# A change to a kernel

A Trainium2 kernel in raw Bass. Each change is traced through the code before it is run; then its result is given, and at the end why.

## The inputs

From the reference program:

~~~python
kernel_name = 'mk_seq_preln_d1_jaxref_r4_864439'
_drawn_inputs = setup_inputs
def setup_inputs(seed: int=0):
    np.random.seed(seed)
    _w = jnp.asarray
    def _L0_attn_setup():
        import jax, jax.numpy as jnp
        import numpy as np
        EPS = 1e-08
        def elu_feature_map(x):
            return jax.nn.elu(x) + 1.0
        key = jax.random.key(seed)
        ks = jax.random.split(key, 5)
        B, S, D = (2, 1024, 256)
        scale = 1.0 / np.sqrt(D).astype(np.float32)
        x = jax.random.normal(ks[0], (B, S, D), dtype=jnp.float32)
        Wq = jax.random.normal(ks[1], (D, D), dtype=jnp.float32) * scale
        Wk = jax.random.normal(ks[2], (D, D), dtype=jnp.float32) * scale
        Wv = jax.random.normal(ks[3], (D, D), dtype=jnp.float32) * scale
        Wo = jax.random.normal(ks[4], (D, D), dtype=jnp.float32) * scale
        return {'x': x, 'Wq': Wq, 'Wk': Wk, 'Wv': Wv, 'Wo': Wo}
    _L0_attn_in = _L0_attn_setup()
    def _L0_ffn_setup():
        import jax, jax.numpy as jnp
        import numpy as np
        E, H, I = (8, 256, 128)
        NG, TKG, TOPK = (4, 2, 4)
        SCALE = 2.5
        def _mlp(x, wg, wu, wd):
            return jax.nn.silu(x @ wg) * (x @ wu) @ wd
        key = jax.random.key(seed)
        ks = jax.random.split(key, 8)
        s = 0.02
        return {'hidden_states': jax.random.normal(ks[0], (32, 64, H), jnp.float32), 'gate_w': jax.random.normal(ks[1], (E, H), jnp.float32) * np.float32(np.sqrt(2.0 / H)), 'correction_bias': jnp.zeros((E,), jnp.float32), 'Wg': jax.random.normal(ks[2], (E, H, I), jnp.float32) * s, 'Wu': jax.random.normal(ks[3], (E, H, I), jnp.float32) * s, 'Wd': jax.random.normal(ks[4], (E, I, H), jnp.float32) * s, 'Wg_s': jax.random.normal(ks[5], (H, I), jnp.float32) * s, 'Wu_s': jax.random.normal(ks[6], (H, I), jnp.float32) * s, 'Wd_s': jax.random.normal(ks[7], (I, H), jnp.float32) * s}
    _L0_ffn_in = _L0_ffn_setup()
    _d = {'L0_attn_x': _L0_attn_in['x'], 'L0_attn_Wq': _L0_attn_in['Wq'], 'L0_attn_Wk': _L0_attn_in['Wk'], 'L0_attn_Wv': _L0_attn_in['Wv'], 'L0_attn_Wo': _L0_attn_in['Wo'], 'L0_ffn_gate_w': _L0_ffn_in['gate_w'], 'L0_ffn_correction_bias': _L0_ffn_in['correction_bias'], 'L0_ffn_Wg': _L0_ffn_in['Wg'], 'L0_ffn_Wu': _L0_ffn_in['Wu'], 'L0_ffn_Wd': _L0_ffn_in['Wd'], 'L0_ffn_Wg_s': _L0_ffn_in['Wg_s'], 'L0_ffn_Wu_s': _L0_ffn_in['Wu_s'], 'L0_ffn_Wd_s': _L0_ffn_in['Wd_s']}
    _x0 = _d['L0_attn_x']
    _d['L0_attn_x'] = jax.random.normal(jax.random.fold_in(jax.random.key(seed), 1), (16, 512, 256), dtype=_x0.dtype)
    del _x0
    return _d
def setup_inputs(seed=0):
    import zlib
    import numpy as np
    out = dict(_drawn_inputs(seed))
    spreads = {'L0_ffn_correction_bias': (0.0, 0.8)}
    factors = {'L0_attn_Wq': 4.311,
     'L0_ffn_gate_w': 4.889,
     'L0_ffn_Wg': 3.602,
     'L0_ffn_Wu': 3.56,
     'L0_ffn_Wd': 3.563,
     'L0_ffn_Wg_s': 4.876,
     'L0_ffn_Wu_s': 4.775,
     'L0_ffn_Wd_s': 4.799}
    for name, (base, spread) in spreads.items():
        noise = np.random.default_rng([zlib.crc32(name.encode()), seed]).standard_normal(out[name].shape)
        drawn = base * np.exp(spread * noise) if base else spread * noise
        out[name] = jnp.asarray(drawn.astype(out[name].dtype))
    for name, factor in factors.items():
        out[name] = (out[name] * factor).astype(out[name].dtype)
    return out
~~~

## The kernel

This version passes the check below. Parts that the changes do not touch are left out, as marked.

~~~python
import concourse.bass as bass
from concourse import mybir
from contextlib import ExitStack
import numpy as np
B, S, D = 16, 512, 256
H, DH = 16, 16
E, FF = 8, 128
GROUPS, TOP_GROUPS, TOP_K = 4, 2, 4
ROUTE_SCALE = 2.5
LN_EPS, ATT_EPS, ROUTE_EPS = 1e-5, 1e-8, 1e-20
P = 128
# ... lines 12 to 44 stand in the diff
def linear_attention_moe(nc, x, w_qkvo, w_gate_up, w_down, w_router, bias, consts, out):
    f32, f32r = mybir.dt.float32, mybir.dt.float32r
    ALU, ACT, AX = mybir.AluOpType, mybir.ActivationFunctionType, mybir.AxisListType
    ctx = ExitStack()
    with ctx:
        def sb(name, shape, dt=f32):
            return ctx.enter_context(nc.sbuf_tensor(name, shape, dt))
        def ps(name, shape):
            return ctx.enter_context(nc.psum_tensor(name, shape, f32))
        def sem(name):
            return ctx.enter_context(nc.semaphore(name))
        wa_hi, wa_lo = (sb(f"wa_{n}", [P, KC, 4 * D], f32r) for n in ("hi", "lo"))
        wg_hi, wg_lo = (sb(f"wg_{n}", [P, SLOTS, 2, KC, FF], f32r) for n in ("hi", "lo"))
        wd_hi, wd_lo = (sb(f"wd_{n}", [P, SLOTS, D], f32r) for n in ("hi", "lo"))
        wr_parts = sb("wr_parts", [P, KC, 2, E], f32r)
        wr_raw = sb("wr_raw", [P, KC, E])
        bias_sb = sb("bias_sb", [P, E])
# ... lines 62 to 102 stand in the diff
        w_rec = sb("w_rec", [P, SUBS])
# ... lines 104 to 113 stand in the diff
        x_v = x.rearrange("b (s p) d -> b p s d", p=P)
        out_v = out.rearrange("b (s p) d -> b p s d", p=P)
        staged = [sem(f"staged{i}") for i in range(2)]
# ... lines 117 to 123 stand in the diff
        turn_hi = sem("turn_hi")
        exp_done = sem("exp_done")
        relu_done = sem("relu_done")
# ... lines 127 to 134 stand in the diff
        cw_ready = sem("cw_ready")
        cw_stored = sem("cw_stored")
        cw_loaded = [sem(f"cw_loaded{i}") for i in range(CW)]
        cw_used = sem("cw_used")
# ... lines 139 to 145 left out
        chain_a, chain_e = sem("chain_a"), sem("chain_e")
        def wait(eng, s, value):
            if isinstance(value, int) and value <= 0:
                return
            eng.wait_ge(s, value)
        def wait_filled(eng, b, part):
            eng.wait_ge(filled, USES * b + USE[part] + 1)
        def wait_drained(eng, b, *parts, fill=None):
            need = [0, 0]
            for part in parts:
                n = USE[part]
                need[n % 2] = max(need[n % 2], n // 2 + 1)
            if fill:
                n = USE[fill]
                need[n % 2] = max(need[n % 2], n // 2)
            for j in range(2):
                if need[j] or (fill and USE[fill] % 2 == j):
                    wait(eng, drained[j], USES // 2 * b + need[j])
# ... lines 164 to 169 stand in the diff
                step(SCHEDULE, k * 2 + 1, k, 1)
                step(SCHEDULE, k * 2 + 2, k + 1, 0)
            step(EXPERTS, B - 1, (B - 1) // 2, 1)
        PIECES = []
# ... lines 174 to 181 left out
        for s in range(0, SLOTS, 4):
            n = min(4, SLOTS - s)
            PIECES.append((w_down[:, s * D:(s + n) * D], n * D,
# ... lines 185 to 190 stand in the diff
            def load_x(b):
                sp.dma_start(x_in[:, :, :], x_v[b] if isinstance(b, int) else
                             x_v[bass.ds(b, 1)].rearrange("a p s d -> p (a s) d")).then_inc(x_loaded, 16)
# ... lines 194 to 196 left out
            sp.dma_start(wr_raw[:, :, :], w_router).then_inc(small_in, 16)
            for n, (src, cols, _, _) in enumerate(PIECES):
                if n >= 2:
                    sp.wait_ge(split_lo, n - 1)
# ... lines 201 to 208 stand in the diff
                        load_cw(b, parity, i + CW)
                    elif name == "ln2_stats":
                        wait_drained(sp, a, ("wo", 1))
                        next_x(a)
                    elif name == "weights_turn":
                        wait_drained(sp, a, ("weights_turn", 0))
                        sp.dma_start(cw_dram[pa].rearrange("e (s p) -> (e s) p", p=P), cw_t[:, :])\
                            .then_inc(cw_stored, 16)
                    elif name == "result":
                        sp.wait_ge(y_drained, 2 * b + 2)
                        sp.dma_start(out_v[b] if isinstance(b, int) else
                                     out_v[bass.ds(b, 1)].rearrange("a p s d -> p (a s) d"),
                                     x_mid[parity][:, :, :]).then_inc(out_sent[parity], 16)
            def next_x(a):
                load_x((a + 1) % B)
            def load_cw(b, parity, e):
# ... lines 225 to 227 left out
                sp.dma_start(cw_all[:, e % CW, :], cw_dram[parity, e].partition_broadcast(P))\
                    .then_inc(cw_loaded[e % CW], 16)
            run(step, sp)
            sp.wait_ge(out_sent[0], 16 * (B // 2))
            sp.wait_ge(out_sent[1], 16 * (B // 2))
# ... lines 233 to 243 stand in the diff
                    if e == 0:
                        act.wait_ge(g_drained, 2 * SLOTS * b + 2)
                    else:
                        act.wait_ge(cw_used, E * b + e)
# ... lines 248 to 255 stand in the diff
                        nc.scalar.activation(et[:, i % ET, :], g_bank[2 * i % GB][:, :], ACT.Tanh,
                                             scale=0.5).then_inc(tanh_done, 1)
                    elif name == "split":
# ... lines 259 to 281 stand in the diff
                        nc.scalar.activation(expo[:, n % 2, :], expo[:, n % 2, :], ACT.Exp, scale=-1.0)\
# ... lines 283 to 286 left out
                    elif name == "q_split":
                        wait_drained(act, a, ("q", i))
                        for j in range(2):
                            nc.scalar.activation(q_hi[:, i, j, :], qf[:, i, :], ACT.Copy,
                                                 scale=cst[:, C_EO + j:C_EO + j + 1]).then_inc(q_hi_done, 1)
                    elif name == "k_turn":
                        wait_filled(act, a, part)
# ... lines 294 to 299 stand in the diff
                            .then_inc(expn_done, 1)
                    elif name == "weights_turn":
                        wait_filled(act, a, part)
                        wait(act, cw_stored, 16 * a)
                        nc.scalar.activation(cw_t[:, :], bank_of(part)[0:E * SUBS, 0:P], ACT.Copy)\
                            .then_inc(drained[USE[part] % 2], 1)
# ... lines 306 to 312 stand in the diff
                    if e == 0:
                        return
                    r = (e - 1) % CW
                    pool.wait_ge(cw_loaded[r], 16 * (E // CW * b + (e - 1) // CW + 1))
                    pool.wait_ge(g_drained, 2 * SLOTS * b + 2 * e + 2)
                    nc.gpsimd.tensor_tensor(et[:, e % ET, :], et[:, e % ET, :], cw_all[:, r, :], ALU.mult)\
                        .then_inc(cw_used, 1)
                def h_low(e):
                    pool.wait_ge(h_hi_done, SLOTS * b + e + 1)
                    nc.gpsimd.tensor_tensor(h_lo[:, e % HR, :], et[:, e % ET, :],
                                            h_hi[:, e % HR, :].bitcast(f32), ALU.subtract)\
                        .then_inc(h_lo_done, 1)
                for name, i in parts:
                    if name == "up":
# ... lines 327 to 355 stand in the diff
                    m0, m1, v0, v1 = (stats[:, :, j] for j in (1, 4, 2, 5))
                    nc.vector.tensor_tensor(m_sum[:, :], m0, m1, ALU.add)
                    nc.vector.tensor_tensor(m_dif[:, :], m0, m1, ALU.subtract)
                    link(nc.vector.tensor_tensor(v_sum[:, :], v0, v1, ALU.add))
                    nc.vector.tensor_scalar(mean[:, :], m_sum[:, :], 0.5, None, ALU.mult)
                    nc.vector.scalar_tensor_tensor(m_dif[:, :], m_dif[:, :], 0.25, m_dif[:, :],
                                                   ALU.mult, ALU.mult)
# ... lines 363 to 369 stand in the diff
                                                       rstd[:, s:s + 1], ALU.subtract, ALU.mult)
                    last.then_inc(norm_ready, 1)
                def beaten(values, n, cmp, eq, before, rank):
# ... lines 373 to 376 left out
                    link(nc.vector.tensor_tensor(cmp[:, :, :, 1, :], eq[:, :, :, :],
                                                 before.unsqueeze(1).broadcast_to([P, SUBS, n, n]),
                                                 ALU.mult))
# ... lines 380 to 387 stand in the diff
                                                       g_bank[2 * i % GB][:, :], ALU.add, ALU.mult)\
# ... lines 389 to 395 left out
                    elif name == "result":
                        dve.wait_ge(down_done, SLOTS * b + SLOTS)
                        for j in range(2):
                            xm = x_mid[parity][:, 2 * j:2 * j + 2, :]
# ... lines 400 to 417 stand in the diff
                    elif name in ("k", "q"):
                        n = 2 * i + (name == "q")
                        dve.wait_ge(exp_done, 4 * a + n + 1)
                        dst = kf if name == "k" else qf
# ... lines 422 to 428 left out
                    elif name == "q_split":
                        for j in range(2):
                            dve.wait_ge(q_hi_done, 4 * a + 2 * i + j + 1)
                            nc.vector.scalar_tensor_tensor(q_lo[:, i, j, :], qf[:, i, :],
                                                           cst[:, C_EO + j:C_EO + j + 1],
                                                           q_hi[:, i, j, :].bitcast(f32),
                                                           ALU.mult, ALU.subtract).then_inc(q_lo_done, 1)
# ... lines 436 to 467 stand in the diff
                            wait(dve, out_sent[pa], 16 * half_of(b, half, parity))
                        nc.vector.tensor_tensor(x_mid[pa][:, 2 * i:2 * i + 2, :],
# ... lines 470 to 478 left out
                    elif name == "route":
# ... lines 480 to 497 left out
                        link(nc.vector.reciprocal(w_rec[:, :], w_sum[:, :]))
                        nc.vector.scalar_tensor_tensor(cw[:, :, :].rearrange("p e s -> p s e"), w_sel[:, :, :],
# ... lines 500 to 507 stand in the diff
        @block.tensor
        def _(pe):
# ... lines 510 to 517 left out
            WA, WG, WD = (wa_hi, wa_lo), (wg_hi, wg_lo), (wd_hi, wd_lo)
            AT = (at_hi, at_lo)
            ALL = slice(None)
            def step(parts, b, half, parity):
                a, pa = b + 1, 1 - parity
                XT, XA = (xt_hi[parity], xt_lo[parity]), (xt_hi[pa], xt_lo[pa])
                for name, i in parts:
                    part = (name, i)
                    if name in BANKED:
                        bk = bank_of(part)
# ... lines 528 to 534 stand in the diff
                        for kc in range(KC):
                            last = product(g_bank[n % GB][:, :], cols(WG, ALL, i, n % 2, kc, ALL),
                                           cols(XT, ALL, kc, ALL), kc == 0, kc == KC - 1)
                        last.then_inc(g_filled, 1)
                    elif name == "down":
# ... lines 540 to 544 left out
                        for s in range(SUBS):
                            last = product(y_bank[s // 2][:, s % 2, :],
                                           (h_hi[:, i % HR, s * P:(s + 1) * P], h_lo[:, i % HR, s * P:(s + 1) * P]),
# ... lines 548 to 561 stand in the diff
                                                       norm[:, s, (i % 2) * P:(i % 2 + 1) * P], ident)
                        last.then_inc(filled, 1)
                    elif name in ("v", "wo"):
                        if name == "v":
                            wait_drained(pe, a, ("turn", 0), ("turn", 1), fill=part)
# ... lines 567 to 573 stand in the diff
                            for kc in range(KC):
                                last = product(bk[:, j * D:(j + 1) * D], cols(AT, ALL, kc, slice(s * P, (s + 1) * P)),
# ... lines 576 to 584 left out
                    elif name == "k_turn":
                        wait_drained(pe, a, ("k", i), fill=part)
                        for c in range(SUBS - 1):
                            last = nc.tensor.transpose(bk[:, c * P:(c + 1) * P], kf[:, i, c * P:(c + 1) * P], ident)
                        last.then_inc(filled, 1)
# ... lines 590 to 597 stand in the diff
                        wait_drained(pe, a, fill=part)
# ... lines 599 to 601 left out
                        for j in range(2):
                            cs = slice((c0 + j) * P, (c0 + j + 1) * P)
                            last = product(bk[:, j * 2 * P:(j + 1) * 2 * P].rearrange("p (h q) -> p h q", h=2),
                                           (k_hi[rows, m, cs], k_lo[rows, m, cs]),
# ... lines 606 to 633 stand in the diff
                            ss = slice(s * P, (s + 1) * P)
                            dst = bk[:, s * 2 * E:(s + 1) * 2 * E]
                            for kc in range(KC):
# ... lines 637 to 639 left out
                                last = nc.tensor.matmul(dst[:, 0:E], XA[1][:, kc, ss], wr_parts[:, kc, 0, :],
                                                        start=False, stop=(kc == KC - 1), skip_group_check=True)
                        last.then_inc(filled, 1)
                    elif name == "weights_turn":
                        wait_drained(pe, a, fill=part)
                        pe.wait_ge(cw_ready, a + 1)
# ... lines 646 to 671 stand in the diff
    from concourse.bass_utils import run_bass_kernel_spmd
    g = {k.removeprefix("L0_"): np.asarray(v) for k, v in inputs.items()}
    qkvo = np.concatenate([g["attn_" + n].T for n in ("Wq", "Wk", "Wv", "Wo")], axis=1)
    gate = np.concatenate([g["ffn_Wg_s"][None], g["ffn_Wg"]])
    up = np.concatenate([g["ffn_Wu_s"][None], g["ffn_Wu"]])
    down = np.concatenate([g["ffn_Wd_s"][None], g["ffn_Wd"]])
# ... lines 678 to 697 left out
~~~

## The check

Each version is built for the chip and then run in the instruction-level simulator with its race detector on. The run must end, and the outputs must be finite and agree with the reference within bounds. A version can fail by a data race, a semaphore race, a deadlock, NaN or inf, wrong values, a read of memory that it has not written, or a refusal by the build. The simulator fills memory that was never written with NaN and refuses most reads of bytes that still belong to an earlier tile.

## Change 1, to the kernel above

~~~diff
--- before.py
+++ after.py
@@ -12,33 +12,49 @@
 SUBS = S // P
 KC = D // P
 MH = P // DH
-VW = DH + 1
+PAIRS = H // 2
 PER_G = E // GROUPS
 SLOTS = E + 1
 ET, HR, CW, SM, GB = 3, 3, 4, 8, 3
-def score_parts(m, half):
-    out = [("state", m * SUBS + c) for c in (2 * half, 2 * half + 1) if c]
-    return out + [("scores", 4 * (2 * m + half) + g) for g in range(4)]
-def value_parts(m, half):
-    return [("values", 2 * m + half)]
+def scores(j, g):
+    return [("scores", 4 * j + g)]
+def values(j, g):
+    return [("values", 4 * j + g)]
+def states(m):
+    return [("state", m * SUBS + c) for c in range(1, SUBS)]
+def scores_and_values(j, between):
+    out = []
+    for g in range(4):
+        out += scores(j, g) + values(j - 1, g)
+        out += between.get(g, [])
+    return out
 SCHEDULE = (
-    [("ln1_stats", 0), ("gate", 0), ("up", 0), ("ln1_apply", 0), ("split", 0), ("gate", 1), ("up", 1),
-     ("turn", 0), ("turn", 1), ("split", 1), ("down", 0), ("gate", 2),
-     ("v", 0), ("k", 0), ("v", 1), ("q", 0), ("k_split", 0), ("up", 2), ("k_turn", 0),
-     ("q_split", 0), ("k", 1), ("split", 2), ("q", 1), ("down", 1), ("k_split", 1), ("q_split", 1), ("k_turn", 1)]
-    + score_parts(0, 0) + [("gate", 3)] + value_parts(0, 0) + [("up", 3)]
-    + score_parts(0, 1) + [("down", 2), ("split", 3)] + value_parts(0, 1) + [("gate", 4)]
-    + score_parts(1, 0) + [("up", 4)] + value_parts(1, 0) + [("split", 4), ("down", 3)]
-    + score_parts(1, 1) + [("gate", 5)] + value_parts(1, 1) + [("up", 5), ("down", 4), ("split", 5), ("gate", 6)]
-    + [("turn", 2), ("turn", 3), ("up", 6), ("down", 5), ("wo", 0), ("wo", 1), ("split", 6), ("ln2_stats", 0),
-       ("gate", 7), ("up", 7), ("ln2_apply", 0), ("split", 7), ("down", 6),
-       ("turn", 4), ("turn", 5), ("gate", 8), ("router", 0), ("up", 8), ("route", 0), ("split", 8),
-       ("down", 7), ("down", 8), ("weights_turn", 0), ("result", 0)]
+    [("gate", 0), ("up", 0), ("turn", 0), ("turn", 1), ("split", 0), ("gate", 1),
+     ("k", 0), ("q", 0), ("up", 1), ("k", 1), ("q", 1), ("k_split", 0), ("q_split", 0), ("split", 1),
+     ("down", 0), ("v", 0), ("v", 1), ("k_split", 1), ("q_split", 1), ("gate", 2),
+     ("k_turn", 0), ("k_turn", 1), ("cum", 0), ("cum", 1), ("up", 2)]
+    + states(0) + scores(0, 0) + scores(0, 1) + [("split", 2), ("down", 1)] + scores(0, 2) + scores(0, 3)
+    + [("gate", 3)]
+    + scores_and_values(1, {1: [("den_turn", 0)], 2: [("up", 3)], 3: [("den_turn", 1)]})
+    + [("inter", 0), ("split", 3), ("down", 2)]
+    + scores(2, 0) + scores(2, 1) + [("gate", 4)]
+    + scores(2, 2) + values(1, 0) + values(1, 1) + scores(2, 3) + values(1, 2) + values(1, 3)
+    + [("inter", 1), ("up", 4)] + states(1) + [("down", 3), ("split", 4)]
+    + scores_and_values(3, {0: [("spread", 0)], 1: [("gate", 5)], 3: [("up", 5)]})
+    + [("inter", 2), ("split", 5), ("down", 4)]
+    + values(3, 0) + values(3, 1) + values(3, 2) + values(3, 3)
+    + [("inter", 3), ("gate", 6), ("spread", 1), ("up", 6), ("split", 6), ("down", 5),
+       ("wo", 0), ("wo", 1), ("ln2_stats", 0),
+       ("gate", 7), ("up", 7), ("ln2_apply", 0), ("down", 6), ("split", 7),
+       ("turn", 2), ("turn", 3), ("ln1_stats", 0), ("ln1_apply", 0), ("gate", 8), ("router", 0), ("up", 8),
+       ("route", 0), ("down", 7), ("split", 8), ("down", 8), ("weights_turn", 0), ("result", 0)]
 )
 EXPERT_PARTS = ("gate", "up", "split", "down", "result")
+FIRST_NORM = [("ln1_stats", 0), ("ln1_apply", 0)]
 ATTENTION = [x for x in SCHEDULE if x[0] not in EXPERT_PARTS]
 EXPERTS = [x for x in SCHEDULE if x[0] in EXPERT_PARTS]
-BANKED = ("turn", "v", "k", "q", "k_turn", "state", "scores", "wo", "router", "weights_turn")
+BANKED = ("turn", "v", "k", "q", "k_turn", "state", "scores", "den_turn", "spread", "wo", "router",
+          "weights_turn")
 USE = {x: n for n, x in enumerate(x for x in SCHEDULE if x[0] in BANKED)}
 USES = len(USE)
 assert USES % 2 == 0
@@ -62,41 +78,46 @@
         cst = sb("cst", [P, CONST_COLS])
         ident = cst[:, C_IDENT:C_IDENT + P]
         causal = cst[:, C_CAUSAL:C_CAUSAL + P]
-        block_mask = cst[:, C_BLOCK:C_BLOCK + MH * VW]
+        block_mask = cst[:, C_BLOCK:C_BLOCK + P]
+        one = cst[:, C_ONE:C_ONE + 1]
         before_e = cst[:, C_TIE_E:C_TIE_E + E * E].rearrange("p (a b) -> p a b", a=E)
         before_g = cst[:, C_TIE_G:C_TIE_G + GROUPS * GROUPS].rearrange("p (a b) -> p a b", a=GROUPS)
         power = cst[:, C_POW:C_POW + SUBS]
         x_in = sb("x_in", [P, SUBS, D])
         x_mid = [sb(f"x_mid{i}", [P, SUBS, D]) for i in range(2)]
-        norm = sb("norm", [P, SUBS, D])
+        norm1 = sb("norm1", [P, SUBS, D])
         at_hi, at_lo = (sb(f"at_{n}", [P, KC, S], f32r) for n in ("hi", "lo"))
+        num_t = sb("num_t", [P, KC, S])
+        norm2 = num_t[:, :, :].rearrange("p k (a d) -> p (k a) d", d=D)
         xt_hi, xt_lo = ([sb(f"xt_{n}{i}", [P, KC, S], f32r) for i in range(2)] for n in ("hi", "lo"))
         kf, qf = sb("kf", [P, KC, S]), sb("qf", [P, KC, S])
         expo = sb("expo", [P, 2, S])
         k_hi, k_lo = (sb(f"k_{n}", [P, KC, S], f32r) for n in ("hi", "lo"))
         q_hi, q_lo = (sb(f"q_{n}", [P, KC, 2, S], f32r) for n in ("hi", "lo"))
         k_tok = sb("k_tok", [P, KC, SUBS - 1, P])
-        v_aug = sb("v_aug", [P, SUBS, H, VW])
+        v_win = sb("v_win", [P, SUBS, PAIRS, 3, DH])
         scores = sb("scores", [P, SM, 4, P])
-        stage = scores[:, :, :, :].rearrange("p (a s) h q -> p a (s h q)", a=2)
-        st = sb("st", [P, 2, MH * VW])
-        st_new = sb("st_new", [P, MH * VW])
-        den = sb("den", [P, 2, MH])
-        rden = sb("rden", [P, 2, MH])
+        st = sb("st", [P, SUBS - 1, P])
+        st_new = sb("st_new", [P, P])
+        den = sb("den", [P, SUBS, MH])
+        rden = sb("rden", [P, KC, SUBS, MH])
         stats = sb("stats", [P, SUBS, 6])
         m_sum, m_dif, v_sum, mean = (sb(n, [P, SUBS]) for n in ("m_sum", "m_dif", "v_sum", "mean"))
         veps = sb("veps", [P, SUBS])
         rstd = sb("rstd", [P, SUBS])
+        spare = num_t[:, :, :].rearrange("p k n -> p (k n)")
+        def compared(at, n):
+            c, q = at + SUBS * n * 2 * n, SUBS * n * n
+            return (spare[:, at:c].rearrange("p (s a t b) -> p s a t b", s=SUBS, a=n, t=2),
+                    spare[:, c:c + q].rearrange("p (s a b) -> p s a b", s=SUBS, a=n))
+        e_cmp, e_eq = compared(0, E)
+        g_cmp, g_eq = compared(3 * SUBS * E * E, GROUPS)
         logit = sb("logit", [P, SUBS, E])
         sig = sb("sig", [P, SUBS, E])
         sig_c = sb("sig_c", [P, SUBS, E])
         g_sum = sb("g_sum", [P, SUBS, GROUPS])
-        g_cmp = sb("g_cmp", [P, SUBS, GROUPS, 2, GROUPS])
-        g_eq = sb("g_eq", [P, SUBS, GROUPS, GROUPS])
         g_rank = sb("g_rank", [P, SUBS, GROUPS])
         choice = sb("choice", [P, SUBS, E])
-        e_cmp = sb("e_cmp", [P, SUBS, E, 2, E])
-        e_eq = sb("e_eq", [P, SUBS, E, E])
         e_rank = sb("e_rank", [P, SUBS, E])
         w_sel = sb("w_sel", [P, SUBS, E])
         w_sum = sb("w_sum", [P, SUBS])
@@ -104,10 +125,11 @@
         cw = sb("cw", [P, E, SUBS])
         cw_t = sb("cw_t", [E * SUBS, P])
         cw_all = sb("cw_all", [P, CW, S])
+        stage = cw_all[:, :, :].rearrange("p (a s) n -> p a (s n)", a=2)
         et = sb("et", [P, ET, S])
         h_hi, h_lo = (sb(f"h_{n}", [P, HR, S], f32r) for n in ("hi", "lo"))
         bank = [ps(f"bank{i}", [P, S]) for i in range(2)]
-        o_bank = ps("o_bank", [P, 2, MH * VW])
+        o_bank = ps("o_bank", [P, S])
         g_bank = [ps(f"g_bank{i}", [P, S]) for i in range(GB)]
         y_bank = [ps(f"y_bank{i}", [P, 2, D]) for i in range(2)]
         cw_dram = nc.dram_tensor("cw_dram", [2, E, S], f32, kind="Internal").ap()
@@ -117,7 +139,7 @@
         small_in = sem("small_in")
         split_hi = sem("split_hi")
         split_lo = sem("split_lo")
-        ones_set = sem("ones_set")
+        zeros_set = sem("zeros_set")
         x_loaded = sem("x_loaded")
         filled = sem("filled")
         drained = [sem(f"drained{i}") for i in range(2)]
@@ -127,8 +149,14 @@
         k_hi_done, k_lo_done = sem("k_hi_done"), sem("k_lo_done")
         q_hi_done, q_lo_done = sem("q_hi_done"), sem("q_lo_done")
         state_done = sem("state_done")
+        values_done = sem("values_done")
         o_filled = sem("o_filled")
-        heads_done = sem("heads_done")
+        num_done = sem("num_done")
+        cum_done = sem("cum_done")
+        qk_done = sem("qk_done")
+        rden_done = sem("rden_done")
+        rden_wide = sem("rden_wide")
+        att_hi_done, att_lo_done = sem("att_hi_done"), sem("att_lo_done")
         var_ready, rstd_ready = sem("var_ready"), sem("rstd_ready")
         norm_ready = sem("norm_ready")
         expn_done = sem("expn_done")
@@ -164,6 +192,7 @@
         def bank_of(part):
             return bank[USE[part] % 2]
         def run(step, eng):
+            step(FIRST_NORM, -2, -1, 0)
             step(ATTENTION, -1, -1, 1)
             step(SCHEDULE, 0, 0, 0)
             with eng.Fori(0, (B - 2) // 2) as k:
@@ -185,6 +214,10 @@
                            wd_hi[:, s:s + n].rearrange("p s n -> p (s n)"),
                            wd_lo[:, s:s + n].rearrange("p s n -> p (s n)")))
         NP = len(PIECES)
+        SPLIT_EVERY = 4
+        def piece_after(parts, t):
+            n = KC + t // SPLIT_EVERY
+            return n if parts is ATTENTION and t % SPLIT_EVERY == 0 and n <= NP else None
         block = ctx.enter_context(nc.Block())
         @block.sync
         def _(sp):
@@ -201,8 +234,10 @@
                 sp.dma_start(stage[:, n % 2, 0:cols], src).then_inc(staged[n % 2], 16)
             def step(parts, b, half, parity):
                 a, pa = b + 1, 1 - parity
-                if parts is not ATTENTION:
-                    for e in range(4):
+                if parts is EXPERTS or parts is SCHEDULE:
+                    if isinstance(b, int) and b == 0:
+                        sp.wait_ge(split_lo, NP)
+                    for e in range(CW):
                         load_cw(b, parity, e)
                 for name, i in parts:
                     if name == "down" and i < E - CW:
@@ -233,11 +268,16 @@
             sp.wait_ge(x_loaded, 16 * (B + 1))
         @block.scalar
         def _(act):
-            for n, (_, cols, hi, _) in enumerate(PIECES):
-                act.wait_ge(staged[n % 2], 16 * (n // 2 + 1))
-                nc.scalar.activation(hi, stage[:, n % 2, 0:cols], ACT.Copy).then_inc(split_hi, 1)
+            def weights_high(n):
+                if n < NP:
+                    _, cols, hi, _ = PIECES[n]
+                    act.wait_ge(staged[n % 2], 16 * (n // 2 + 1))
+                    nc.scalar.activation(hi, stage[:, n % 2, 0:cols], ACT.Copy).then_inc(split_hi, 1)
+                else:
+                    nc.scalar.activation(wr_parts[:, :, 0, :], wr_raw[:, :, :], ACT.Copy).then_inc(split_hi, 1)
             act.wait_ge(small_in, 48)
-            nc.scalar.activation(wr_parts[:, :, 0, :], wr_raw[:, :, :], ACT.Copy).then_inc(split_hi, 1)
+            for n in range(KC):
+                weights_high(n)
             def step(parts, b, half, parity):
                 a, pa = b + 1, 1 - parity
                 def h_high(e):
@@ -248,8 +288,10 @@
                     wait(act, down_done, SLOTS * b + e - HR + 1)
                     nc.scalar.activation(h_hi[:, e % HR, :], et[:, e % ET, :], ACT.Copy)\
                         .then_inc(h_hi_done, 1)
-                for name, i in parts:
+                for t, (name, i) in enumerate(parts):
                     part = (name, i)
+                    if piece_after(parts, t) is not None:
+                        weights_high(piece_after(parts, t))
                     if name == "gate":
                         act.wait_ge(g_filled, 2 * SLOTS * b + 2 * i + 1)
                         wait(act, h_lo_done, SLOTS * b + i - ET + 1)
@@ -259,23 +301,22 @@
                         h_high(i)
                     elif name == "turn":
                         wait_filled(act, a, part)
-                        dst = at_hi if i < 4 else xt_hi[pa]
+                        dst = at_hi if i < 2 else xt_hi[pa]
                         nc.scalar.activation(dst[:, i % 2, :], bank_of(part)[:, :], ACT.Copy)\
                             .then_inc(turn_hi, 1)
                     elif name == "v":
                         if i == 0:
-                            act.wait_ge(ones_set, 1)
+                            act.wait_ge(zeros_set, 1)
                         wait_filled(act, a, part)
-                        nc.scalar.activation(v_aug[:, 2 * i:2 * i + 2, :, 0:DH],
-                                             bank_of(part)[:, :].rearrange("p (s h d) -> p s h d", s=2, h=H),
+                        nc.scalar.activation(v_win[:, 2 * i:2 * i + 2, :, 0:3:2, :]
+                                             .rearrange("p s g t d -> p (s g) t d"),
+                                             bank_of(part)[:, :].rearrange("p (g t d) -> p g t d", t=2, d=DH),
                                              ACT.Copy).then_inc(drained[USE[part] % 2], 1)
                     elif name in ("k", "q"):
                         n = 2 * i + (name == "q")
                         wait_filled(act, a, part)
-                        if n >= 2:
+                        if i > 0:
                             wait_drained(act, a, (name, i - 1))
-                        else:
-                            wait(act, drained[USE[(name, 1)] % 2], USES // 2 * (a - 1) + USE[(name, 1)] // 2 + 1)
                         nc.scalar.activation(expo[:, n % 2, :], bank_of(part)[:, :], ACT.Relu, scale=-1.0)\
                             .then_inc(relu_done, 1)
                         act.wait_ge(relu_done, 4 * a + n + 1)
@@ -294,6 +335,17 @@
                         nc.scalar.activation(k_tok[:, i, :, :].rearrange("p c d -> p (c d)"),
                                              bank_of(part)[:, 0:(SUBS - 1) * P], ACT.Copy)\
                             .then_inc(drained[USE[part] % 2], 1)
+                    elif name == "den_turn":
+                        act.wait_ge(rden_done, 2 * a + i + 1)
+                        nc.scalar.activation(expo[:, i, :].rearrange("p (a d) -> p a d", d=DH),
+                                             rden[:, i, :, :].rearrange("p s h -> p (s h)").unsqueeze(2)
+                                             .broadcast_to([P, S // DH, DH]), ACT.Copy).then_inc(rden_wide, 1)
+                    elif name == "inter" and i % 2 == 1:
+                        act.wait_ge(o_filled, 2 * a + i // 2 + 1)
+                        nc.scalar.activation(num_t[:, i // 2, :], o_bank[:, :], ACT.Copy).then_inc(num_done, 1)
+                    elif name == "spread":
+                        wait_drained(act, a, part)
+                        nc.scalar.activation(at_hi[:, i, :], num_t[:, i, :], ACT.Copy).then_inc(att_hi_done, 1)
                     elif name == "route":
                         wait_drained(act, a, ("router", 0))
                         nc.scalar.activation(sig[:, :, :], logit[:, :, :], ACT.Exp, scale=-1.0)\
@@ -306,7 +358,8 @@
             run(step, act)
         @block.gpsimd
         def _(pool):
-            nc.gpsimd.memset(v_aug[:, :, :, DH:VW], 1.0).then_inc(ones_set, 1)
+            nc.gpsimd.memset(v_win[:, :, :, 1, :], 0.0).then_inc(zeros_set, 1)
+            pool.wait_ge(small_in, 48)
             def step(parts, b, half, parity):
                 a = b + 1
                 def weigh(e):
@@ -327,29 +380,36 @@
                         weigh(i)
                     elif name == "split":
                         h_low(i)
+                    elif name == "cum":
+                        pool.wait_ge(cum_done, 2 * a + i + 1)
+                        nc.gpsimd.tensor_tensor(expo[:, i, :], expo[:, i, :], qf[:, i, :], ALU.mult)\
+                            .then_inc(qk_done, 1)
                     elif name in ("ln1_apply", "ln2_apply"):
-                        n = 2 * a + (name == "ln2_apply")
-                        pool.wait_ge(var_ready, n + 1)
+                        pool.wait_ge(var_ready, 2 * a + (3 if name == "ln1_apply" else 2))
                         nc.gpsimd.tensor_tensor(rstd[:, :], veps[:, :], power, ALU.pow)\
                             .then_inc(rstd_ready, 1)
             run(step, pool)
         @block.vector
         def _(dve):
-            for n, (_, cols, hi, lo) in enumerate(PIECES):
+            dve.wait_ge(small_in, 48)
+            def weights_low(n):
                 dve.wait_ge(split_hi, n + 1)
-                nc.vector.tensor_tensor(lo, stage[:, n % 2, 0:cols], hi.bitcast(f32), ALU.subtract)\
-                    .then_inc(split_lo, 1)
-            dve.wait_ge(split_hi, NP + 1)
-            nc.vector.tensor_tensor(wr_parts[:, :, 1, :], wr_raw[:, :, :],
-                                    wr_parts[:, :, 0, :].bitcast(f32), ALU.subtract).then_inc(split_lo, 1)
+                if n < NP:
+                    _, cols, hi, lo = PIECES[n]
+                    nc.vector.tensor_tensor(lo, stage[:, n % 2, 0:cols], hi.bitcast(f32), ALU.subtract)\
+                        .then_inc(split_lo, 1)
+                else:
+                    nc.vector.tensor_tensor(wr_parts[:, :, 1, :], wr_raw[:, :, :],
+                                            wr_parts[:, :, 0, :].bitcast(f32), ALU.subtract).then_inc(split_lo, 1)
             def step(parts, b, half, parity):
                 a, pa = b + 1, 1 - parity
-                own = [0]
+                own = [0 if parts is FIRST_NORM else CHAIN_A * a + CHAIN_NORM]
                 def link(ins):
                     own[0] += 1
                     ins.then_inc(chain_a, 1)
-                    dve.wait_ge(chain_a, CHAIN_A * a + own[0])
-                def layernorm_stats(src):
+                    dve.wait_ge(chain_a, own[0])
+                def layernorm_stats(src, n):
+                    wait(dve, norm_ready, n - 1)
                     for s in range(SUBS):
                         last = nc.vector.bn_stats(stats[:, s, :], src[:, s, :])
                     link(last)
@@ -363,7 +423,7 @@
                     link(nc.vector.tensor_scalar(v_sum[:, :], v_sum[:, :], 1.0 / D, LN_EPS, ALU.mult, ALU.add))
                     nc.vector.tensor_tensor(veps[:, :], m_dif[:, :], v_sum[:, :], ALU.add)\
                         .then_inc(var_ready, 1)
-                def layernorm_apply(src, n):
+                def layernorm_apply(src, norm, n):
                     dve.wait_ge(rstd_ready, n)
                     for s in range(SUBS):
                         last = nc.vector.tensor_scalar(norm[:, s, :], src[:, s, :], mean[:, s:s + 1],
@@ -380,8 +440,13 @@
                     link(nc.vector.tensor_reduce(rank[:, :, :],
                                                  cmp[:, :, :, :, :].rearrange("p s a t b -> p (s a) (t b)"),
                                                  AX.X, ALU.add))
-                for name, i in parts:
+                if parts is ATTENTION:
+                    for n in range(KC):
+                        weights_low(n)
+                for t, (name, i) in enumerate(parts):
                     part = (name, i)
+                    if piece_after(parts, t) is not None:
+                        weights_low(piece_after(parts, t))
                     if name == "gate":
                         dve.wait_ge(tanh_done, SLOTS * b + i + 1)
                         nc.vector.scalar_tensor_tensor(et[:, i % ET, :], et[:, i % ET, :], 1.0,
@@ -400,18 +465,18 @@
                             nc.vector.tensor_tensor(xm, xm, y_bank[j][:, :, :], ALU.add)\
                                 .then_inc(y_drained, 1)
                     elif name == "ln1_stats":
-                        dve.wait_ge(x_loaded, 16 * a + 16)
-                        layernorm_stats(x_in)
+                        dve.wait_ge(x_loaded, 16 * a + 32)
+                        layernorm_stats(x_in, 2 * a + 3)
                     elif name == "ln1_apply":
-                        layernorm_apply(x_in, 2 * a + 1)
+                        layernorm_apply(x_in, norm1, 2 * a + 3)
                     elif name == "ln2_stats":
                         wait_drained(dve, a, ("wo", 0), ("wo", 1))
-                        layernorm_stats(x_mid[pa])
+                        layernorm_stats(x_mid[pa], 2 * a + 2)
                     elif name == "ln2_apply":
-                        layernorm_apply(x_mid[pa], 2 * a + 2)
+                        layernorm_apply(x_mid[pa], norm2, 2 * a + 2)
                     elif name == "turn":
-                        dve.wait_ge(turn_hi, 6 * a + i + 1)
-                        dst, hi = (at_lo, at_hi) if i < 4 else (xt_lo[pa], xt_hi[pa])
+                        dve.wait_ge(turn_hi, 4 * a + i + 1)
+                        dst, hi = (at_lo, at_hi) if i < 2 else (xt_lo[pa], xt_hi[pa])
                         nc.vector.tensor_tensor(dst[:, i % 2, :], bank_of(part)[:, :],
                                                 hi[:, i % 2, :].bitcast(f32), ALU.subtract)\
                             .then_inc(drained[USE[part] % 2], 1)
@@ -436,32 +501,43 @@
                     elif name == "state":
                         c = i % SUBS
                         wait_filled(dve, a, part)
-                        dst = st[:, 1, :] if c == 1 else st_new[:, :]
+                        dst = st[:, 0, :] if c == 1 else st_new[:, :]
                         if c > 1:
                             wait(dve, state_done, 4 * a + 2 * (i // SUBS) + c - 2)
-                        nc.vector.tensor_tensor(dst, bank_of(part)[:, 0:MH * VW], block_mask, ALU.mult)\
+                        nc.vector.tensor_tensor(dst, bank_of(part)[:, 0:P], block_mask, ALU.mult)\
                             .then_inc(drained[USE[part] % 2], 1)
                         if c > 1:
                             wait_drained(dve, a, part)
-                            nc.vector.tensor_tensor(st[:, c % 2, :], st[:, (c - 1) % 2, :], st_new[:, :],
+                            nc.vector.tensor_tensor(st[:, c - 1, :], st[:, c - 2, :], st_new[:, :],
                                                     ALU.add).then_inc(state_done, 1)
+                    elif name == "cum":
+                        wait_drained(dve, a, ("k", 1), ("q", 1))
+                        nc.vector.tensor_tensor_scan(expo[:, i, :], one.broadcast_to([P, S]), kf[:, i, :], 0.0,
+                                                     ALU.mult, ALU.add).then_inc(cum_done, 1)
                     elif name == "scores":
                         wait_filled(dve, a, part)
-                        wait(dve, o_filled, 4 * a + (i - SM) // 4 + 1)
+                        wait(dve, values_done, 16 * a + i - SM + 1)
                         nc.vector.tensor_tensor(scores[:, i % SM, :, :],
                                                 bank_of(part)[:, :].rearrange("p (h q) -> p h q", h=4),
                                                 causal.unsqueeze(1).broadcast_to([P, 4, P]), ALU.mult)\
                             .then_inc(drained[USE[part] % 2], 1)
-                    elif name == "values":
-                        m, c = i // 2, 2 * (i % 2)
-                        o = o_bank[:, :, :].rearrange("p c (h d) -> p c h d", h=MH)
-                        dve.wait_ge(o_filled, 4 * a + i + 1)
-                        link(nc.vector.tensor_scalar(den[:, :, :], o[:, :, :, DH], ATT_EPS, None, ALU.add))
-                        link(nc.vector.reciprocal(rden[:, :, :], den[:, :, :]))
-                        nc.vector.tensor_tensor(
-                            norm[:, c:c + 2, m * P:(m + 1) * P].rearrange("p c (h d) -> p c h d", h=MH),
-                            o[:, :, :, 0:DH], rden[:, :, :].unsqueeze(3).broadcast_to([P, 2, MH, DH]),
-                            ALU.mult).then_inc(heads_done, 1)
+                    elif name == "den_turn":
+                        wait_filled(dve, a, part)
+                        nc.vector.tensor_reduce(den[:, :, :].rearrange("p s h -> p (s h)"),
+                                                bank_of(part)[:, :].rearrange("p (a d) -> p a d", d=DH),
+                                                AX.X, ALU.add).then_inc(drained[USE[part] % 2], 1)
+                        wait_drained(dve, a, part)
+                        link(nc.vector.tensor_scalar(den[:, :, :], den[:, :, :], ATT_EPS, None, ALU.add))
+                        nc.vector.reciprocal(rden[:, i, :, :], den[:, :, :]).then_inc(rden_done, 1)
+                        dve.wait_ge(rden_done, 2 * a + i + 1)
+                    elif name == "spread":
+                        wait_filled(dve, a, part)
+                        dve.wait_ge(num_done, 2 * a + i + 1)
+                        nc.vector.tensor_tensor(num_t[:, i, :], num_t[:, i, :], bank_of(part)[:, :], ALU.mult)\
+                            .then_inc(drained[USE[part] % 2], 1)
+                        dve.wait_ge(att_hi_done, 2 * a + i + 1)
+                        nc.vector.tensor_tensor(at_lo[:, i, :], num_t[:, i, :], at_hi[:, i, :].bitcast(f32),
+                                                ALU.subtract).then_inc(att_lo_done, 1)
                     elif name == "wo":
                         wait_filled(dve, a, part)
                         if i == 0:
@@ -500,8 +576,8 @@
                                                        ROUTE_SCALE,
                                                        w_rec[:, :].unsqueeze(2).broadcast_to([P, SUBS, E]),
                                                        ALU.mult, ALU.mult).then_inc(cw_ready, 1)
-                if parts is not EXPERTS:
-                    assert own[0] == CHAIN_A, own[0]
+                if isinstance(a, int) and "route" in dict(parts):
+                    assert own[0] == CHAIN_A * (a + 1) + CHAIN_NORM
             def half_of(b, half, parity):
                 return half + 1 if parity == 1 else half
             run(step, dve)
@@ -528,7 +604,7 @@
                     if name in ("gate", "up"):
                         n = 2 * i + (name == "up")
                         if i == 0 and name == "gate":
-                            wait_drained(pe, b, ("turn", 5))
+                            wait_drained(pe, b, ("turn", 3))
                         wait(pe, g_drained, 2 * SLOTS * b + n - GB + 1)
                         if isinstance(b, int) and b == 0:
                             pe.wait_ge(split_lo, KC + i // 2 + 1)
@@ -548,14 +624,11 @@
                                            cols(WD, ALL, i, ALL), i == 0 and s % 2 == 0, i == SLOTS - 1, shared=True)
                         last.then_inc(down_done, 1)
                     elif name == "turn":
-                        if i == 0:
-                            if isinstance(a, int) and a == 0:
-                                pe.wait_ge(small_in, 48)
-                            pe.wait_ge(norm_ready, 2 * a + 1)
-                        elif i in (2, 3):
-                            pe.wait_ge(heads_done, 4 * a + 4)
-                        elif i == 4:
-                            pe.wait_ge(norm_ready, 2 * a + 2)
+                        norm = norm1 if i < 2 else norm2
+                        if isinstance(a, int) and a == 0 and i == 0:
+                            pe.wait_ge(small_in, 48)
+                        if i % 2 == 0:
+                            pe.wait_ge(norm_ready, 2 * a + i // 2 + 1)
                         wait_drained(pe, a, fill=part)
                         for s in range(SUBS):
                             last = nc.tensor.transpose(bk[:, s * P:(s + 1) * P],
@@ -567,7 +640,8 @@
                             if isinstance(a, int) and a == 0:
                                 pe.wait_ge(split_lo, KC)
                         else:
-                            wait_drained(pe, a, ("turn", 2), ("turn", 3), fill=part)
+                            wait_drained(pe, a, fill=part)
+                            pe.wait_ge(att_lo_done, 2 * a + 2)
                         w0 = 2 * D if name == "v" else 3 * D
                         for j in range(2):
                             s = 2 * i + j
@@ -590,8 +664,8 @@
                     elif name == "state":
                         m, c = i // SUBS, i % SUBS
                         wait_drained(pe, a, ("k_turn", m), ("v", (c - 1) // 2), fill=part)
-                        nc.tensor.matmul(bk[:, 0:MH * VW], k_tok[:, m, c - 1, :],
-                                         v_aug[:, c - 1, m * MH:(m + 1) * MH, :].rearrange("p h d -> p (h d)"),
+                        nc.tensor.matmul(bk[:, 0:P].rearrange("p (g t d) -> p g t d", t=2, d=DH),
+                                         k_tok[:, m, c - 1, :], v_win[:, c - 1, m * 4:(m + 1) * 4, 0:3:2, :],
                                          start=True, stop=True).then_inc(filled, 1)
                     elif name == "scores":
                         m, c0, g = i // 8, 2 * (i // 4 % 2), i % 4
@@ -606,28 +680,45 @@
                                            (q_hi[rows, m, :, cs], q_lo[rows, m, :, cs]), True, True)
                         last.then_inc(filled, 1)
                     elif name == "values":
+                        j, g = i // 4, i % 4
+                        m = j // 2
+                        wait_drained(pe, a, ("scores", i), ("v", j % 2))
+                        if j % 2 == 0:
+                            wait(pe, num_done, 2 * a + m)
+                        for c in (2 * (j % 2), 2 * (j % 2) + 1):
+                            for h in range(2):
+                                last = nc.tensor.matmul(
+                                    o_bank[32 * g:32 * g + 32, c * P:(c + 1) * P],
+                                    v_win[:, c, 4 * m + g, h:h + 2, :].rearrange("p t d -> p (t d)"),
+                                    scores[:, i % SM, 2 * (c % 2) + h, :],
+                                    start=(c == 0 and h == 0), stop=False, skip_group_check=True)
+                        last.then_inc(values_done, 1)
+                    elif name == "inter":
                         m = i // 2
-                        wait(pe, heads_done, 4 * a + i)
-                        for c in (2 * (i % 2), 2 * (i % 2) + 1):
-                            r = c % 2
+                        for c in ((1,), (2, 3))[i % 2]:
                             if c == 1:
                                 wait_drained(pe, a, ("state", m * SUBS + 1))
-                            elif c > 1:
+                            else:
                                 pe.wait_ge(state_done, 4 * a + 2 * m + c - 1)
-                            if c:
-                                nc.tensor.matmul(o_bank[:, r, :], qf[:, m, c * P:(c + 1) * P], st[:, c % 2, :],
-                                                 start=(r == 0), stop=False, skip_group_check=True)
-                            for h in range(MH):
-                                n = 4 * i + h // 2
-                                if r == 0 and h % 2 == 0:
-                                    wait_drained(pe, a, ("scores", n), ("v", c // 2))
-                                last = nc.tensor.matmul(o_bank[:, r, h * VW:(h + 1) * VW],
-                                                        scores[:, n % SM, 2 * r + h % 2, :],
-                                                        v_aug[:, c, m * MH + h, :], start=(c == 0 and h == 0),
-                                                        stop=True, skip_group_check=True)
-                        last.then_inc(o_filled, 1)
+                            last = nc.tensor.matmul(o_bank[:, c * P:(c + 1) * P], st[:, c - 1, :],
+                                                    qf[:, m, c * P:(c + 1) * P], start=False, stop=True,
+                                                    skip_group_check=True)
+                        if i % 2 == 1:
+                            last.then_inc(o_filled, 1)
+                    elif name == "den_turn":
+                        wait_drained(pe, a, fill=part)
+                        pe.wait_ge(qk_done, 2 * a + i + 1)
+                        for s in range(SUBS):
+                            last = nc.tensor.transpose(bk[:, s * P:(s + 1) * P], expo[:, i, s * P:(s + 1) * P], ident)
+                        last.then_inc(filled, 1)
+                    elif name == "spread":
+                        wait_drained(pe, a, fill=part)
+                        pe.wait_ge(rden_wide, 2 * a + i + 1)
+                        for s in range(SUBS):
+                            last = nc.tensor.transpose(bk[:, s * P:(s + 1) * P], expo[:, i, s * P:(s + 1) * P], ident)
+                        last.then_inc(filled, 1)
                     elif name == "router":
-                        wait_drained(pe, a, ("turn", 4), ("turn", 5), fill=part)
+                        wait_drained(pe, a, ("turn", 2), ("turn", 3), fill=part)
                         if isinstance(a, int) and a == 0:
                             pe.wait_ge(split_lo, NP + 1)
                         for s in range(SUBS):
@@ -646,26 +737,29 @@
                         nc.tensor.transpose(bk[0:E * SUBS, 0:P], cw[:, :, :].rearrange("p e s -> p (e s)"), ident)\
                             .then_inc(filled, 1)
             run(step, pe)
-CHAIN_A = 30
+CHAIN_NORM = 3
+CHAIN_A = 2 * CHAIN_NORM + 2 + 16
 C_IDENT = 0
 C_CAUSAL = C_IDENT + P
 C_BLOCK = C_CAUSAL + P
-C_EO = C_BLOCK + MH * VW
+C_EO = C_BLOCK + P
 C_TIE_E = C_EO + 2
 C_TIE_G = C_TIE_E + E * E
 C_POW = C_TIE_G + GROUPS * GROUPS
-CONST_COLS = C_POW + SUBS
+C_ONE = C_POW + SUBS
+CONST_COLS = C_ONE + 1
 def constants():
     c = np.zeros((P, CONST_COLS), np.float32)
     p = np.arange(P)
     c[:, C_IDENT:C_IDENT + P] = np.eye(P)
     c[:, C_CAUSAL:C_CAUSAL + P] = p[None, :] >= p[:, None]
-    c[:, C_BLOCK:C_BLOCK + MH * VW] = (p[:, None] // DH) == (np.arange(MH * VW)[None, :] // VW)
+    c[:, C_BLOCK:C_BLOCK + P] = (p[:, None] // DH) == (p[None, :] // DH)
     c[:, C_EO] = (p // DH) % 2 == 0
     c[:, C_EO + 1] = (p // DH) % 2 == 1
     for at, n in ((C_TIE_E, E), (C_TIE_G, GROUPS)):
         c[:, at:at + n * n] = (np.arange(n)[None, :] < np.arange(n)[:, None]).reshape(-1)
     c[:, C_POW:C_POW + SUBS] = -0.5
+    c[:, C_ONE] = 1.0
     return c
 def kernel(**inputs):
     import concourse.bacc as bacc
~~~

### Trace

1. The diff in order.
- The schedule is rebuilt: separate `scores`, `values`, `inter`, `cum`, `den_turn` and `spread` parts, with `k`/`q` ahead of `v`. ln1 for the next item moves to the end, led by `FIRST_NORM`.
- Buffers: `v_win`, `num_t` (also `norm2` and the comparison scratch), `norm1`, `st` with 3 slots, `den`, `rden`. `stage` moves from `scores` to `cw_all`, and `o_bank` becomes [P, 512].
- Semaphores: `values_done`, `num_done`, `cum_done`, `qk_done`, `rden_done`, `rden_wide`, `att_hi_done`, `att_lo_done`. `heads_done` is gone.
- SP: `load_cw` waits for `split_lo` at NP. ACT and DVE spread the weight split over ATTENTION.
- Pool: zeros memset and `cum` product. DVE: scan, reduce, reciprocal, `spread`, new chain counts.
- PE: transposed values, states from `v_win`, `inter`, two new transposes. Constants: 128-wide block mask, `C_ONE`, `CHAIN_A`.

2. Bank counts. BANKED uses: turn 4, k/q/v/k_turn 8, state 6, scores 16, den_turn 2, spread 2, wo 2, router 1, weights_turn 1. That is 42, which is even. Each new fill calls `wait_drained(pe, a, fill=part)`, so use n follows drain n-2. Increments of one `drained` semaphore by ACT and DVE thus stay in use order.

3. Chain counts. `layernorm_stats` has three links, so `FIRST_NORM` ends at 3. One attention item has den_turn 2, ln2 3, ln1 3, and routing. The old 30 less 6 less 8 for the old values gives 16 for routing. The total is 24 = `CHAIN_A`, and the start `CHAIN_A * a + 3` agrees with the assertion.

4. Norm counters. At a=-1, ln1 has n=1: x_loaded 16, var_ready 1, norm_ready 1. At a=0, ln2 is n=2 and ln1 of item 1 is n=3, needing x_loaded 32, which `next_x(0)` supplies after `wo`. PE turn 0 waits for 2a+1 and turn 2 for 2a+2. Both match. Could the first load sit behind the pieces on SP? The piece loop runs straight into `def step`, so no load is there; lines 194-196 are left out and come earlier.

5. Weight split. In `wait_ge(split_lo, KC + i // 2 + 1)` one piece covers two wg slots, 1024 columns. A wd piece is `n*D` = 1024. New `stage` offers 2 × 1024 columns. The wa pieces are left out; KC of them cover 1024 columns each. NP = 2+5+3 = 10. `piece_after` gives n=2 at t=0 up to n=10 at t=32, and ATTENTION is longer than that. SP piece n needs `split_lo` n-1, given at an earlier t, so there is no cycle. `load_cw` for b=0 waits for `split_lo` 10 before it overwrites `stage`.

6. `k` now runs before `v`, whose branch holds the `split_lo` KC wait. Who orders the wa reads? DVE runs `weights_low(0)` and `(1)` before draining turn 0. k0 is use 2, whose fill wait needs drained[0] ≥ 1, the turn 0 drain, so the weights are ready. The turn 1 half of `at_lo` needs the k branch's own turn wait. That branch is in left-out lines 576-584; it cannot be settled here. It remains the main open point.

7. Values. For j=0, g=0, c=0: window h=0 is [even, 0] with start, and h=1 is [0, odd], accumulating. Output is 32 partitions at 32g, a legal column tile. The Trainium skill's PSUM page says a start clears the bits of the whole bank in the written quadrants only. So each g clears its own quadrant once, and c=1..3 first overwrite, then add. `inter` 0 adds c=1 after all of values(0,·), and `inter` 1 adds c=2,3. The zeros come from the Pool memset; ACT waits for `zeros_set` before v, and PE waits for the v drain.

8. `o_bank` reuse. ACT copies after `o_filled` 2a+1; values(2,g) waits for `num_done` 2a+1; the next item's values(0,g) waits for 2(a+1). No PE write meets the ACT read in the bank.

9. `scores` ring. scores 8 waits for `values_done` 16a+1, scores 12 for 16a+5, scores 15 for 16a+8. Values are issued 0 to 15 in order. values 4 to 7 all precede scores 12. Next item, i=0, waits for 16(a+1)-7, values 8 of the previous item. No stall.

10. State. c=1 fills st 0, c=2 fills st 1, c=3 fills st 2. `inter` waits for state_done 4a+2m+1 and +2. For m=1, DVE writes st 0 only after a `filled` that PE issues after `inter` 1; the skill states matmuls complete in program order. Transposed shapes agree: `st` [k, v] against `qf` [k, token] gives [v, token], and the block mask is 16 wide on both axes.

11. Denominator. The scan computes 1·state + k. It overwrites `expo` after the k1 and q1 drains, its last readers. Pool waits for `cum_done` and multiplies by `qf`; PE waits for `qk_done`. Reduction [P,32,16] gives (s,h). `rden_done` precedes the ACT widening, and `rden_wide` precedes `spread`. ACT's unguarded k0/q0 Relu follows `filled` for the next item, later on PE than both spreads. The second reduce into `den` follows the wait for `rden_done`.

12. `num_t` aliases. `spread` multiplies in place, ACT copies to `at_hi`, and DVE subtracts after `att_hi_done`. `norm2` is written after both. PE turns 2 and 3 read it; DVE drains those turns before `route` writes scratch. Scratch is 768+192 = 960 of 1024 floats. The next ACT write of `num_t` needs `o_filled`, behind state drains that DVE issues after `route`.

13. Expert ordering. `gate` i needs `split` i-3, `split` i needs `up` i and `down` i-3, `down` i needs `split` i. All hold through i=8. Load of cw 4 at `down` 0 follows `up` 1; cw 7 at `down` 3 follows `up` 4.

14. SBUF bytes. Weights 71680; router and bias 224; cst 1884; x, norm1, at and num_t 28672; xt 16384; kf, qf, expo 12288; k and q parts 24576; k_tok 3072; v_win 6144; scores 16384; st 2048; den and rden 384; small tensors 1760; cw_all 8192; et 6144; h 12288. The sum is 212124, about 212256 with 32-byte padding. The skill gives about 208 KiB, 212992. It fits by some 700 bytes, narrowly. PSUM is 2+1+3+2 = 8 banks.

15. Weighing. No printed line shows a fault. Open risks are the left-out turn wait for k/q, which would be a race, and the thin SBUF margin. The riskiest new access is `num_t` shared by three uses, closed by `att_hi_done`, `att_lo_done` through `wo`, the turn drains and `o_filled`. The forecast is a pass.

Verdict before the run: it passes the check (chance of passing: 80 in 100).

### Result

The version passed the check.

## Why change 1 passed

A near version failed with a data race:

~~~text
RaceCondition: Single-core race (core 0)
READ(cst) without proper synchronization with prior op WRITE(cst) that updates small_in to 16, but this READ only waited on small_in >= 0. The prior op is SDMA packets on HWDGE queue of SP (qSPDynamicHW) engines 0,1,2,3,4,5,6,7,8,9,10,11,12,13,14,15 (#1 on engine 0).
Prior Instruction I-53 :  SP DMACopy out=[dt.float32@cst_set:[[471, 128], [1, 471]]] in=[dt.float32@in_consts_set:[[471, 128], [1, 471]]] queue=qSPDynamicHW mode=Copy oob_is_err=True cce_op=AluOpType.bypass single_packet=False ant_dge_precooked=True  update:S[small_in]+=16
[cut]
~~~

From that version to this one:

~~~diff
--- before.py
+++ after.py
@@ -37,8 +37,8 @@
     + [("gate", 3)]
     + scores_and_values(1, {1: [("den_turn", 0)], 2: [("up", 3)], 3: [("den_turn", 1)]})
-    + [("inter", 0), ("split", 3), ("down", 2)] + states(1)
+    + [("inter", 0), ("split", 3), ("down", 2)]
     + scores(2, 0) + scores(2, 1) + [("gate", 4)]
     + scores(2, 2) + values(1, 0) + values(1, 1) + scores(2, 3) + values(1, 2) + values(1, 3)
-    + [("inter", 1), ("up", 4), ("down", 3), ("split", 4)]
+    + [("inter", 1), ("up", 4)] + states(1) + [("down", 3), ("split", 4)]
     + scores_and_values(3, {0: [("spread", 0)], 1: [("gate", 5)], 3: [("up", 5)]})
     + [("inter", 2), ("split", 5), ("down", 4)]
@@ -275,6 +275,6 @@
                     nc.scalar.activation(hi, stage[:, n % 2, 0:cols], ACT.Copy).then_inc(split_hi, 1)
                 else:
-                    act.wait_ge(small_in, 48)
                     nc.scalar.activation(wr_parts[:, :, 0, :], wr_raw[:, :, :], ACT.Copy).then_inc(split_hi, 1)
+            act.wait_ge(small_in, 48)
             for n in range(KC):
                 weights_high(n)
@@ -360,4 +360,5 @@
         def _(pool):
             nc.gpsimd.memset(v_win[:, :, :, 1, :], 0.0).then_inc(zeros_set, 1)
+            pool.wait_ge(small_in, 48)
             def step(parts, b, half, parity):
                 a = b + 1
@@ -391,4 +392,5 @@
         @block.vector
         def _(dve):
+            dve.wait_ge(small_in, 48)
             def weights_low(n):
                 dve.wait_ge(split_hi, n + 1)
~~~

The likeliest place to break is the first read of `cst`. `step(FIRST_NORM, -2, -1, 0)` now runs layer norm before any attention part. Pool evaluates `power`, a slice of `cst`, in `nc.gpsimd.tensor_tensor(rstd[:, :], veps[:, :], power, ALU.pow)`. Its `var_ready` wait leads back to DVE's `x_loaded` wait. Neither says that the constants have landed.

In the kernel before the change, DVE first finished the whole weight split. Its `dve.wait_ge(split_hi, NP + 1)` followed ACT's `act.wait_ge(small_in, 48)`, so `var_ready` carried the order to Pool. Change 1 spreads that split over ATTENTION, after `FIRST_NORM`, and the chain is gone.

This version adds `dve.wait_ge(small_in, 48)` at the head of DVE's stream and `pool.wait_ge(small_in, 48)` in Pool's, after the memset and before the first step, and moves ACT's wait out of the `else` branch to its head. The near version lacks the first two. The diff also moves `states(1)` behind `inter` 1, a separate repair that has nothing to do with `cst`: in the near version the states of m=1 could overwrite `st` before `inter` 1 read those of m=0. Its message reports a READ of `cst` that "only waited on small_in >= 0" against I-53, the SP DMA into `cst`. The reader is cut; the Pool `pow` is the likely one.

The message names the write and a read that no wait orders behind it. The Trainium skill's DMA page says that data has landed only at a DMA's full semaphore count, and 48 is three DMAs of 16.

The trace in hindsight. The forecast was right, but the trace never tested the place that mattered. Step 4 followed `x_loaded`, `var_ready` and `norm_ready` through `FIRST_NORM` without asking who orders the `cst` bytes behind `power`. Step 5 recounted the moved weight split without the `small_in` order that the old split carried to DVE and Pool.

Recounted and agreeing: 42 uses, 24 links, 10 pieces, the ring waits, 960 scratch floats and 212124 bytes.

Step 6 left the k/q turn wait to lines left out, and step 4 left the first x load there. The pass settles both for the checker, and the successful build settles step 14's narrow SBUF margin. Nothing here was run on a chip.

To carry over. When a change moves setup work later or puts a new first stage ahead of it, list each engine's first read of every DMA-loaded constant and find the wait, direct or through another engine, that the moved work used to supply.
